# A change to a kernel

A Trainium2 kernel in raw Bass. Each change is traced through the code before it is run; then its result is given, and at the end why.

## The inputs

The reference program's inputs, by name, type and shape:

~~~text
x: float32 [128, 64, 256]
cond_2048: float32 [128, 512]
itok_S_0_1023: int32 [64]
mask_BxS_ik0: int32 [128, 64]
L0_cond_norm_scale: float32 [256]
L0_cond_norm_bias: float32 [256]
L0_cond_Wq: float32 [256, 256]
L0_cond_bq: float32 [256]
L0_cond_Wk: float32 [256, 256]
L0_cond_bk: float32 [256]
L0_cond_Wv: float32 [256, 256]
L0_cond_bv: float32 [256]
L0_cond_film_emb_W: float32 [512, 512]
L0_cond_film_emb_b: float32 [512]
L0_cond_film_norm_scale: float32 [256]
L0_cond_film_norm_bias: float32 [256]
L0_cond_film_out_W: float32 [256, 256]
L0_cond_film_out_b: float32 [256]
L1_cond_W_ada: float32 [512, 768]
L1_cond_b_ada: float32 [768]
L1_cond_gamma: float32 [256]
L1_cond_beta: float32 [256]
L1_cond_W_in: float32 [256, 1024]
L1_cond_conv_w: float32 [512, 1, 4]
L1_cond_conv_b: float32 [512]
L1_cond_W_xp: float32 [512, 96]
L1_cond_W_dt: float32 [64, 512]
L1_cond_b_dt: float32 [512]
L1_cond_A_log: float32 [512, 16]
L1_cond_D_param: float32 [512]
L1_cond_W_out: float32 [512, 256]
~~~

## The kernel

This version passes the check below. Parts that the changes do not touch are left out, as marked.

~~~python
from contextlib import ExitStack
import concourse.bass as bass
from concourse import mybir
ALU = mybir.AluOpType
ACT = mybir.ActivationFunctionType
AX = mybir.AxisListType
F32 = mybir.dt.float32
I32 = mybir.dt.int32
P = 128
BATCH, STEPS, D = 128, 64, 256
COND = 512
HEADS = 16
DH = D // HEADS
FB = D // P
TILES = BATCH * STEPS // P
SEQS = P // STEPS
DI, DS, DTR, TAPS = 512, 16, 64, 4
CB = DI // P
KC = COND // P
T = 4
CHUNKS = STEPS // T
TOK = T * P
ITEMS = DS * T
GROUP = 4
HALF = T // 2
BLOCK = GROUP * HALF
BLOCKS = ITEMS // BLOCK
HTOK = HALF * P
DECAY_BANKS = 4
ON_SCALAR = (1, 3, 5, 16, 26, 36, 45, 47, 49, 51, 53, 55, 57, 59, 61, 63)
RING = 8
LAG = 5
EPS = 1e-5
XRING = 10
AHEAD = 2
# ... lines 36 to 41 stand in the diff
    x_tok = x.rearrange("b t f -> (b t) f")
    mask_flat = mask.rearrange("b t -> (b t)")
    resid = nc.dram_tensor("resid", (BATCH * STEPS, D), F32, kind="Internal").ap()
    normed = nc.dram_tensor("normed", (BATCH * STEPS, D), F32, kind="Internal").ap()
    ssm_out = nc.dram_tensor("ssm_out", (BATCH, STEPS, D), F32, kind="Internal").ap()
    resid_seq = resid.rearrange("(b t) f -> b t f", t=STEPS)
    normed_seq = normed.rearrange("(b t) f -> b t f", t=STEPS)
    with ExitStack() as ctx:
        def sem(name):
            return ctx.enter_context(nc.semaphore(name))
        def sb(name, shape, stack=ctx, dt=F32):
            return stack.enter_context(nc.sbuf_tensor(name, shape, dt))
# ... lines 54 to 59 stand in the diff
        eye_sum = sb("eye_sum", [P, 2 * DS])
        w_out = sb("w_out", [P, CB, D])
        d_diag = sb("d_diag", [P, CB, P])
        decay_rate = sb("decay_rate", [P, CB, DS])
        taps = sb("taps", [P, CB, TAPS])
        col = sb("col", [P, 32])
        conv_bias, dt_bias, d_col = (col[:, 4 * i:4 * i + 4] for i in range(3))
        ns_col, nb_col, bk_col, fns_col, fnb_col = (col[:, 12 + 2 * i:14 + 2 * i] for i in range(5))
        fb_col = col[:, 22:26]
        mod_scale = sb("mod_scale", [P, D])
        mod_shift = sb("mod_shift", [P, D])
        mod_gate = sb("mod_gate", [P, D])
        attn_mem = ExitStack()
        xt = sb("xt", [P, XRING, D], attn_mem)
# ... lines 74 to 90 left out
        mask_i = sb("mask_i", [STEPS, P], attn_mem, I32)
        mask_f = sb("mask_f", [STEPS, P], attn_mem)
        keep = sb("keep", [P, TILES], attn_mem)
        order_i = sb("order_i", [1, STEPS], attn_mem, I32)
        order_f = sb("order_f", [1, 2, STEPS], attn_mem)
        mask_bc = sb("mask_bc", [P, MRING, P], attn_mem, I32)
# ... lines 97 to 108 left out
        kT = sb("kT", [P, 2, FB * SEQS, STEPS], attn_mem)
# ... lines 110 to 119 left out
        x1 = sb("x1", [P, 2, D], attn_mem)
        xh = sb("xh", [P, 2, D], attn_mem)
        attn_mem.close()
        ssm_mem = ExitStack()
        xg = sb("xg", [P, T, D], ssm_mem)
        hT = sb("hT", [P, FB, TOK], ssm_mem)
        raw = sb("raw", [P, CB, (TAPS - 1) * P + TOK], ssm_mem)
        tmp = sb("tmp", [P, CB, TOK], ssm_mem)
        dtrT = sb("dtrT", [P, TOK], ssm_mem)
        xs, dtT, dtx, zs = ([None, None] for _ in range(4))
        for par in range(2):
            xs[par] = sb(f"xs{par}", [P, CB, TOK], ssm_mem)
            dtT[par] = sb(f"dtT{par}", [P, CB, TOK], ssm_mem)
# ... lines 133 to 149 stand in the diff
        y_bank = bank[0:HALF]
        dec_bank = bank[2:2 + DECAY_BANKS]
        side_bank = bank[6:8]
        s_x = [sem(f"x_loaded{i}") for i in range(XRING)]
        s_mk = [sem(f"mask_row_loaded{i}") for i in range(MRING)]
        s_cols = sem("columns_loaded")
        s_attn_w = sem("attention_weights_loaded")
        s_cond = sem("conditioning_loaded")
        s_ssm_w = sem("mamba_weights_loaded")
        s_pool = sem("pool_constants")
        s_const = sem("constants_done")
        s_ve = sem("vector_setup")
        s_ae = sem("scalar_setup")
# ... lines 163 to 170 left out
        S = {n: sem(n) for n in names}
# ... lines 172 to 174 left out
        def apart(eng):
            eng.sem_inc(s_apart, 1)
        def later(eng, s, tile, need=1):
            eng.wait_ge(s, tile + need)
        def reuse(eng, s, tile, slots):
            if tile >= slots:
                eng.wait_ge(s, tile + (1 - slots))
        def attention_iterations(eng, iteration):
# ... lines 183 to 193 left out
        s_xs, s_zs = sem("xs_ready"), sem("zs_ready")
        s_softexp, s_dt = sem("softplus_steps"), sem("dt_ready")
        s_dtxT = sem("dt_times_x")
        s_decay = sem("decay_ready")
        s_turned = sem("decay_turned")
        s_kept = sem("state_decayed")
        s_state = sem("state_updated")
        s_scaled_p = sem("state_scaled_gpsimd")
        s_scaled_a = sem("state_scaled_scalar")
        s_summed = sem("scaled_state_summed")
        s_skip = sem("skip_term_added")
        s_gated = sem("y_gated")
        s_yo = sem("y_rows_ready")
# ... lines 207 to 214 stand in the diff
        s_log0 = sem("first_softplus_logs")
        s_carry0 = sem("first_conv_carry_vector")
        s_tap_v = sem("second_chunk_taps_added_vector")
        s_out = sem("out_stored")
        B1, B2, B3 = ITEMS, 2 * ITEMS, 3 * ITEMS
        def at(start, *slots):
            return tuple(start + s for s in slots)
        SLOTS = {"dtr": at(B1, 13, 14), "out1": at(B3, 9, 10, 11), "dt0": at(B1, 18), "z0": at(B1, 16, 17),
                 "bcT": at(B1, 20, 21), "dt1": at(B1, 23), "bc": at(B1, 24, 25), "z1": at(B1, 28, 29),
                 "dt2": at(B1, 27), "z2": at(B1, 32, 33), "dt3": at(B1, 31), "z3": at(B1, 35, 36),
                 "h0": at(0, 38), "h1": at(0, 39), "u0": at(0, 43, 44), "u1": at(0, 46, 48), "u2": at(0, 50, 52),
                 "u3": at(0, 54, 55), "out0": at(B2, 60, 61, 63),
                 "x0": at(B1, 57), "x1": at(B1, 59), "x2": at(B2, 2), "x3": at(B2, 5)}
# ... lines 228 to 230 left out
        MOVE_AFTER = {"dtr": 2, "bcT": 2}
        X_COPY = tuple(SLOTS[f"x{t}"][0] + 1 for t in range(T))
        MODULATE, CARRY, LN = at(0, 14, 18), B1 + 9, B1 + 36
        SOFTPLUS = at(B1, *range(39, 39 + 2 * CB))
        ROWS = {"out1": B3 + 12, "out0": B3 + 0}
        BODIES = range(CHUNKS + 1)
        FIRST = [(0, "h0"), (0, "h1"), (0, "u0"), (0, "u1"), (0, "u2"), (0, "u3"), (1, "h0"), (1, "h1"), (1, "u0"),
                 (1, "u1"), (0, "z0"), (0, "z1"), (0, "dtr"), (0, "dt0"), (0, "dt1"), (1, "u2"), (0, "dt2"), (0, "bcT"),
                 (0, "dt3"), (1, "u3"), (0, "bc"), (0, "z2"), (0, "z3"), (0, "x0"), (0, "x1")]
        FIRST_SIDES = [(k, job) for k, job in FIRST if job[0] != "z"]
        BY_VECTOR = [(k, job) for k, job in FIRST if (k, job) in ((1, "u2"), (1, "u3")) or job[0] == "z"]
        def chunk_at(c, i, position):
            k = c + 2 - position // ITEMS
            return k if position % ITEMS == i and 0 <= k < CHUNKS else None
        SEQUENCE = {(job, k): n for n, (k, job) in enumerate(FIRST_SIDES)}
        COMPLETED = {(job, k): n for n, (k, job) in enumerate(FIRST)}
        for c in BODIES:
            for i in range(ITEMS):
                for job in SLOTS:
                    first, last = chunk_at(c, i, SLOTS[job][0]), chunk_at(c, i, SLOTS[job][-1])
                    if first is not None:
                        SEQUENCE[job, first] = len(SEQUENCE)
# ... lines 253 to 256 left out
        def side_of(k, job):
            if job[0] == "z" and k == 0:
                return dec_bank[int(job[1])]
            return side_bank[side_turn(k, job)[0]]
        def filled(eng, k, job):
            eng.wait_ge(s_side_filled, COMPLETED[job, k] + 1)
        def moved(eng, k, job):
            b, turn = side_turn(k, job)
            eng.wait_ge(s_side_moved[b], turn + 1)
        def side_free(eng, k, job):
            b, turn = side_turn(k, job)
            if turn > 0:
                eng.wait_ge(s_side_moved[b], turn)
        def reached(eng, s, value):
            if value > 0:
                eng.wait_ge(s, value)
# ... lines 273 to 279 left out
        def taps_of(k):
            return POOL_TAPS if k != 1 else [(m, j) for m, j in POOL_TAPS if m >= HALF]
        def taps_to(k):
            return sum(len(taps_of(p)) for p in range(k))
        def taps_added(eng, k):
            eng.wait_ge(s_tapadd, taps_to(k + 1))
            if k == 1:
                eng.wait_ge(s_tap_v, HALF * (TAPS - 1))
        def softplus_steps(k):
            return k * (CB + 1) - (k > 0)
        def scanned(c):
            return 0 <= c < CHUNKS
        def item_of(i):
            block, k = i // BLOCK, i % BLOCK
            return block % (DS // GROUP) * GROUP + k % GROUP, block // (DS // GROUP) * HALF + k // GROUP
        def index_of(n, t):
# ... lines 296 to 318 stand in the diff
                eng.wait_ge(s_xh_out[q], 16 * TILES // 2 + 16)
        def mamba_sync(sp):
            attention_over(sp)
            sp.wait_ge(s_step, 5)
            def gather(c):
                for t in range(T):
                    row = sp.value_load(order[0:1, bass.ds(c * T + t, 1)], min_val=0, max_val=STEPS - 1)
                    sp.dma_start(gathered(c)[:, t:t + 1, :], normed_seq[:, bass.ds(row, 1), :]).then_inc(s_xg1 if c == 1 else s_xg, 16)
            gather(0)
            gather(1)
# ... lines 329 to 365 stand in the diff
        def mamba_gpsimd(gp):
# ... lines 367 to 372 stand in the diff
                    gp.tensor_tensor(gathered(c), gathered(c), mod_scale[:, None, :].to_broadcast([P, T, D]),
                                     ALU.mult).then_inc(s_modulated, 1)
                else:
                    gp.wait_ge(s_modulated, modulations(c) + 1)
                    gp.tensor_tensor(gathered(c), gathered(c), mod_shift[:, None, :].to_broadcast([P, T, D]),
                                     ALU.add).then_inc(s_modulated, 1)
            def scale_state(c, i):
                dst, h, cn = scaling(gp, c, i)
                apart(gp)
                gp.tensor_scalar(dst, h, cn, 1.0, ALU.mult, ALU.mult).then_inc(s_scaled_p, 1)
            def add_tap(k, which, step):
                m, j = POOL_TAPS[which]
                if (m, j) not in taps_of(k):
# ... lines 386 to 388 left out
                if step == 0:
                    if j == 0:
                        gp.wait_ge(s_tap0, k * CB + m + 1)
                    reached(gp, s_tapadd, done)
                    apart(gp)
                    gp.tensor_scalar(tap[:, :], raw[:, m, j * P:j * P + TOK], taps[:, m, j:j + 1], 1.0,
                                     ALU.mult, ALU.mult).then_inc(s_tapmul, 1)
                else:
                    gp.wait_ge(s_tapmul, done + 1 - len(POOL_TAPS))
                    gp.tensor_tensor(x, x, tap[:, :], ALU.add).then_inc(s_tapadd, 1)
            def softplus_times_x(k, m, step):
                v = dtT[k % 2][:, m, :]
                if step == 0:
                    gp.wait_ge(s_softexp, softplus_steps(k + 1))
                    gp.tensor_tensor(v, v, tmp[:, m, :], ALU.add).then_inc(s_dt, 1)
                else:
                    gp.wait_ge(s_dt, k * CB + m + 1)
                    gp.tensor_tensor(tmp[:, m, :], v, xs[k % 2][:, m, :], ALU.mult).then_inc(s_dtxT, 1)
            def carry(k):
                taps_added(gp, k)
                apart(gp)
# ... lines 410 to 417 stand in the diff
                        add_tap(k, step // 2, step % 2)
                k = chunk_at(c, i, CARRY)
                if k is not None:
                    carry(k)
                for step, position in enumerate(MODULATE):
                    k = chunk_at(c, i, position)
                    if k is not None:
                        modulate(k, step)
                for step, position in enumerate(SOFTPLUS):
                    k = chunk_at(c, i, position)
                    if k is not None:
                        softplus_times_x(k, step // 2, step % 2)
            gp.wait_ge(s_modulated, modulations(1))
            for step in range(2):
                modulate(1, step)
            for which, (m, j) in enumerate(POOL_TAPS):
                if m == HALF:
                    for step in range(2):
                        add_tap(1, which, step)
            for c in BODIES:
                for i in range(ITEMS):
                    slot(c, i)
        def mamba_tensor(pe):
# ... lines 441 to 443 left out
            def turn_decay(c, i):
                n, t = item_of(i)
                pe.wait_ge(s_decay, (c * BLOCKS + i // BLOCK) * GROUP * CB + n % GROUP * CB + CB)
                reached(pe, s_state, c * ITEMS + i + 1 - DECAY_BANKS)
                if c == 0 and i < DECAY_BANKS:
                    pe.wait_ge(s_z0, i + 1)
                for m in range(CB):
                    mm = pe.transpose(dec_bank[i % DECAY_BANKS][:, m * P:(m + 1) * P],
                                      decay[:, i // BLOCK % 2, n % GROUP, m, t % HALF * P:(t % HALF + 1) * P],
                                      ident[:, :])
                mm.then_inc(s_turned, 1)
            def sum_state(c, i):
                n, t = item_of(i)
                scaled_item(pe, c, i)
                for m in range(CB):
                    mm = pe.matmul(y_bank[t % HALF][:, m * P:(m + 1) * P], scaled[:, i % RING, m * P:(m + 1) * P],
# ... lines 460 to 462 left out
            def skip_term(c, t):
                if t == 0:
                    pe.wait_ge(s_xs, c + 1)
                reached(pe, s_gated, c * T + t - HALF + 1)
                for m in range(CB):
                    mm = pe.matmul(y_bank[t % HALF][:, m * P:(m + 1) * P], d_diag[:, m, :],
# ... lines 469 to 471 left out
            def fill(k, job, piece):
                pieces = len(SLOTS[job])
                side = side_of(k, job)
# ... lines 475 to 478 left out
                if kind == "out":
                    if piece == 0:
                        pe.wait_ge(s_gated, k * T + 2 * b + 2)
# ... lines 482 to 486 left out
                elif kind == "z":
                    mm = pe.matmul(side[:, :], w_in[:, piece, DI + b * P:DI + (b + 1) * P], hidden(k)[:, piece, :],
                                   start=(piece == 0), stop=(piece == FB - 1))
                elif kind == "h":
                    pe.wait_ge(s_modulated, FB + b + 1 if k == 0 else modulations(k + 1))
                    for t in range(T):
                        mm = pe.transpose(side[:, t * P:(t + 1) * P], gathered(k)[:, t, b * P:(b + 1) * P], ident[:, :])
                elif kind == "u":
                    if piece == 0:
                        moved(pe, k, "h1")
                    mm = pe.matmul(side[:, :], w_in[:, piece, b * P:(b + 1) * P], hidden(k)[:, piece, :],
# ... lines 498 to 504 left out
                elif kind == "bcT":
# ... lines 506 to 508 left out
                elif kind == "bc":
                    if piece == 0:
                        moved(pe, k, "bcT")
                    for t in (2 * piece, 2 * piece + 1):
                        mm = pe.matmul(side[:, t * 2 * DS:(t + 1) * 2 * DS], bcT[:, t * P:(t + 1) * P], eye_sum[:, :],
# ... lines 514 to 523 left out
            SKIPS = [index_of(0, t) + LAG - 1 for t in range(T)]
            def slot(c, i):
                if i + 2 < ITEMS:
                    if scanned(c):
                        turn_decay(c, i + 2)
                elif scanned(c + 1):
                    turn_decay(c + 1, i + 2 - ITEMS)
                if scanned(c) and i in SKIPS:
# ... lines 532 to 537 left out
                if i >= LAG and scanned(c):
                    sum_state(c, i - LAG)
                if i < LAG and scanned(c - 1):
                    sum_state(c - 1, i - LAG + ITEMS)
# ... lines 542 to 546 left out
            for c in BODIES:
                for i in range(ITEMS):
                    slot(c, i)
        def mamba_scalar(act):
            attention_over(act)
            act.wait_ge(s_ssm_w, 16 * 7)
            def make_decay(c, block, e):
                half, n, m = block // (DS // GROUP), block % (DS // GROUP) * GROUP + e // CB, e % CB
                reached(act, s_turned, c * ITEMS + (block - 2) * BLOCK + GROUP + e // CB + 1)
# ... lines 556 to 559 left out
            def move(k, job):
                filled(act, k, job)
                side = side_of(k, job)
                kind, b = (job[:-1], int(job[-1])) if job[-1].isdigit() else (job, 0)
                if kind == "z":
                    ins = act.activation(zs[k % 2][:, b, :], side[:, :], ACT.Copy)
                elif kind == "h":
                    ins = act.activation(hidden(k)[:, b, :], side[:, :], ACT.Copy)
                elif kind == "u":
# ... lines 569 to 572 left out
                    ins = act.activation(raw[:, b, (TAPS - 1) * P:], side[:, :], ACT.Copy)
                elif kind == "dtr":
                    ins = act.activation(dtrT[:, :], side[:, :], ACT.Copy)
                elif kind == "bcT":
                    ins = act.activation(bcT[:, :], side[:, :], ACT.Copy)
                elif kind == "bc":
                    ins = act.activation(bc[:, k % 2, :, :].rearrange("p a b -> p (a b)"),
                                         side[:, 0:T * 2 * DS], ACT.Copy)
                elif kind == "dt":
                    if b == 0:
                        reached(act, s_decay, (k - 1) * BLOCKS * GROUP * CB)
                    act.activation(dtT[k % 2][:, b, :], side[:, :], ACT.Relu, bias=dt_bias[:, b:b + 1])
                    ins = act.activation(tmp[:, b, :], side[:, :], ACT.Abs, bias=dt_bias[:, b:b + 1])
                ins.then_inc(s_side_moved[side_turn(k, job)[0]], 1)
                if kind == "u":
                    moved(act, k, job)
                    if b == 0:
                        reached(act, s_skip, (k - 1) * T)
# ... lines 591 to 604 left out
                if k == 0:
                    act.wait_ge(s_z0, CB)
                else:
                    for b in range(CB):
                        moved(act, k, f"z{b}")
                z = zs[k % 2][:, :, :].rearrange("p a b -> p (a b)")
                act.activation(z, z, ACT.Silu).then_inc(s_zs, 1)
            def softplus_log(k):
                act.wait_ge(s_softexp, softplus_steps(k) + CB)
                act.activation(flat, flat, ACT.Ln, bias=1.0).then_inc(s_softexp, 1)
            def slot(c, i):
                for e in (2 * (i % BLOCK), 2 * (i % BLOCK) + 1):
                    if i // BLOCK + 1 < BLOCKS:
                        if scanned(c):
# ... lines 619 to 627 stand in the diff
                    if k is not None and job[:3] != "out" and job[0] != "x":
                        move(k, job)
                for start, silu in ((SILU, silu_x), (SILU + B1, silu_z)):
                    k = chunk_at(c, i, start)
                    if k is not None:
                        silu(k)
                k = chunk_at(c, i, LN)
                if k is not None:
                    softplus_log(k)
            for k, job in FIRST:
                if job == "dtr":
                    silu_x(k)
                    act.activation(decay_rate[:, :, :], decay_rate[:, :, :], ACT.Exp).then_inc(s_prep_a, 1)
                    act.wait_ge(s_prep_a, 1)
# ... lines 642 to 650 left out
            for c in BODIES:
                for i in range(ITEMS):
                    slot(c, i)
            final_rows(act, 1)
        def mamba_vector(ve):
            attention_over(ve)
            def keep_state(c, i):
                n, t = item_of(i)
                h = state[:, n, :] if t % HALF == 0 else fresh[:, n % GROUP, :]
                ve.wait_ge(s_turned, c * ITEMS + i + 1)
                reached(ve, s_state, c * ITEMS + i + 1 - GROUP)
                ve.tensor_tensor(dec_bank[i % DECAY_BANKS][:, :], dec_bank[i % DECAY_BANKS][:, :], h, ALU.mult)\
                    .then_inc(s_kept, 1)
            def feed_state(c, i):
                n, t = item_of(i)
                if n == 0:
                    moved(ve, c, f"x{t}")
                ve.wait_ge(s_kept, c * ITEMS + i + 1)
                scaled_item(ve, c, i - (BLOCK if t % HALF == 0 else ITEMS // 2))
                ve.scalar_tensor_tensor(state_of(n, t), dtx[c % 2][:, t, :], bc[:, c % 2, t, n:n + 1],
                                        dec_bank[i % DECAY_BANKS][:, :], ALU.mult, ALU.add).then_inc(s_state, 1)
            def gate(c, t):
                if t == 0:
                    ve.wait_ge(s_zs, c + 1)
                ve.wait_ge(s_summed, c * ITEMS + index_of(DS - 1, t) + 1)
                z = zs[c % 2][:, :, t * P:(t + 1) * P]
                ve.tensor_tensor(z, y_bank[t % HALF][:, :].rearrange("p (a b) -> p a b", b=P), z, ALU.mult)\
                    .then_inc(s_gated, 1)
# ... lines 679 to 686 stand in the diff
                ve.sem_inc(s_yo, 1)
            def copy_x(k, t):
                filled(ve, k, f"x{t}")
                ve.tensor_copy(dtx[k % 2][:, t, :], side_of(k, f"x{t}")[:, :])\
                    .then_inc(s_side_moved[side_turn(k, f"x{t}")[0]], 1)
            def two_slots(c, i):
                if scanned(c):
                    keep_state(c, i)
                    keep_state(c, i + 1)
                for t in range(T):
                    if scanned(c - 1) and t >= HALF and i == index_of(0, t) + 2 - ITEMS // 2:
                        gate(c - 1, t)
                    if scanned(c) and t < HALF and i == index_of(0, t) + 2 + ITEMS // 2:
                        gate(c, t)
                if scanned(c):
# ... lines 702 to 705 left out
                for s in (i, i + 1):
                    for t in range(T):
# ... lines 708 to 714 left out
            def first_modulation():
                blocks = [xg[:, :, b * P:(b + 1) * P] for b in range(FB)]
                ve.wait_ge(s_xg, 16 * T)
                for b, g in enumerate(blocks):
                    ve.tensor_tensor(g, g, mod_scale[:, None, b * P:(b + 1) * P].to_broadcast([P, T, P]), ALU.mult)\
                        .then_inc(s_modulated, 1)
                for b, g in enumerate(blocks):
                    ve.wait_ge(s_modulated, b + 1)
                    ve.tensor_tensor(g, g, mod_shift[:, None, b * P:(b + 1) * P].to_broadcast([P, T, P]), ALU.add)\
                        .then_inc(s_modulated, 1)
            def first_taps(k, m, s_added):
                x = xs[k][:, m, :]
                ve.wait_ge(s_tap0, k * CB + m + 1)
                for j in range(TAPS - 1):
                    done = m * (TAPS - 1) + j
                    reached(ve, s_added, done)
                    ve.scalar_tensor_tensor(x, raw[:, m, j * P:j * P + TOK], taps[:, m, j:j + 1], x, ALU.mult, ALU.add)\
                        .then_inc(s_added, 1)
            def first_carry(m):
                ve.wait_ge(s_tapadd, (m + 1) * (TAPS - 1))
                ve.tensor_copy(raw[:, m, 0:(TAPS - 1) * P], raw[:, m, TOK:TOK + (TAPS - 1) * P]).then_inc(s_carry0, 1)
            def first_move(k, job):
                b, side = int(job[1]), side_of(k, job)
                filled(ve, k, job)
                if job[0] == "z":
                    ve.tensor_copy(zs[k][:, b, :], side[:, :]).then_inc(s_z0, 1)
                else:
# ... lines 742 to 745 left out
                    ve.tensor_scalar(xs[k][:, b, :], raw[:, b, (TAPS - 1) * P:], taps[:, b, TAPS - 1:TAPS],
                                     conv_bias[:, b:b + 1], ALU.mult, ALU.add).then_inc(s_tap0, 1)
            def first_softplus():
                for m in range(CB):
                    v = dtT[0][:, m, :]
                    ve.wait_ge(s_log0, m + 1)
                    ve.tensor_tensor(v, v, tmp[:, m, :], ALU.add).then_inc(s_dt, 1)
# ... lines 753 to 756 left out
            for m in range(CB):
                first_taps(0, m, s_tapadd)
                if m < HALF:
                    first_carry(m)
            for m in range(HALF, CB):
                first_carry(m)
            for m in range(HALF):
                first_taps(1, m, s_tap_v)
            for k, job in BY_VECTOR:
                if job == "z2":
                    first_softplus()
                first_move(k, job)
            copy_x(0, 0)
            ve.wait_ge(s_zeroed, 1)
# ... lines 771 to 782 stand in the diff
                for dst, src in ((ns_col, norm_scale), (nb_col, norm_bias), (bk_col, bk),
                                 (fns_col, film_norm_scale), (fnb_col, film_norm_bias), (fb_col, film_b),
                                 (conv_bias, conv_b), (dt_bias, b_dt), (d_col, D_param)):
                    sp.dma_start(dst, src.rearrange("(c p) -> p c", p=P)).then_inc(s_cols, 16)
            sp.dma_start(cond_s[:, :], cond).then_inc(s_cond, 16)
            sp.dma_start(film_w[:, :, :], film_W.rearrange("(c p) n -> p c n", p=P)).then_inc(s_cond, 16)
            sp.dma_start(ada_w[:, :, :], W_ada.rearrange("(c p) n -> p c n", p=P)).then_inc(s_cond, 16)
            sp.dma_start(b_mod[:, :], b_ada.rearrange("(a n) -> a n", a=1)).then_inc(s_cond, 16)
            sp.dma_start(gamma_bc[:, :], gamma.rearrange("(a n) -> a n", a=1).to_broadcast([P, D])).then_inc(s_cond, 16)
            sp.dma_start(beta_bc[:, :], beta.rearrange("(a n) -> a n", a=1).to_broadcast([P, D])).then_inc(s_cond, 16)
            sp.dma_start(mask_i[:, :], mask_flat.rearrange("(k p) -> k p", p=P)).then_inc(s_cond, 16)
            sp.dma_start(order_i[:, :], itok.rearrange("(a n) -> a n", a=1)).then_inc(s_cond, 16)
            for dst, src in ((w_qv[:, :, 0:D], Wq), (w_qv[:, :, D:2 * D], Wv), (w_k[:, :, :], Wk),
# ... lines 796 to 799 left out
            def load(k):
                reuse(sp, S["x1_ready"], k, XRING)
                apart(sp)
                sp.dma_start(xt[:, k % XRING, :], x_tok[k * P:(k + 1) * P, :]).then_inc(s_x[k % XRING], 16)
                reuse(sp, S["mneg_ready"], k, MRING)
                apart(sp)
# ... lines 806 to 808 left out
            def iteration(j, stages):
# ... lines 810 to 812 left out
                if 7 in stages:
                    k = j - 7
                    later(sp, S["xh_ready"], k)
                    apart(sp)
                    sp.dma_start(normed[k * P:(k + 1) * P, :], xh[:, k % 2, :]).then_inc(s_xh_out[k % 2], 16)
                if 6 in stages:
                    k = j - 6
                    later(sp, S["x1_ready"], k)
                    apart(sp)
                    sp.dma_start(resid[k * P:(k + 1) * P, :], x1[:, k % 2, :]).then_inc(s_x1_out[k % 2], 16)
                if j == 3:
                    for dst, src in ((w_in[:, :, :], W_in), (w_xp[:, :, :], W_xp), (w_out[:, :, :], W_out)):
# ... lines 825 to 832 left out
        def _(gp):
# ... lines 834 to 850 left out
            def iteration(j, stages):
                done = [n for n, stage in enumerate((1, 5, 7)) if stage in stages]
                if done:
                    p, n = (j - 1) % 2, slice(done[0], done[-1] + 1)
                    for norm in done:
                        later(gp, S[("x_meanvar", "y_meanvar", "x1_meanvar")[norm]], j - (1, 5, 7)[norm])
                    apart(gp)
                    gp.tensor_scalar(rstd[:, n, p, 1:2], mv[:, n, p, 1:2], EPS, None, ALU.add).then_inc(S["var_plus"], 1)
# ... lines 859 to 863 left out
                if 3 in stages:
# ... lines 865 to 867 left out
                    gp.tensor_tensor(kk, kk, krec[:, :, None].to_broadcast([P, FB * SEQS, STEPS]), ALU.mult)\
                        .then_inc(S["k_normed"], 1)
                if 5 in stages:
                    k = j - 5
                    reuse(gp, S["ynT_ready"], k, 1)
                    apart(gp)
                    normalise(yn[:, :], yt[:, :], 1, k % 2, "y_norm")
                if 7 in stages:
                    k = j - 7
                    gp.wait_ge(s_xh_out[k % 2], 16 * (k // 2) + 16)
                    apart(gp)
                    normalise(xh[:, k % 2, :], x1[:, k % 2, :], 2, k % 2, "xh_ready")
                if 0 in stages:
                    gp.wait_ge(s_mk[j % MRING], 16 * (j // MRING) + 16)
                    reuse(gp, S["k_biased"], j, MRING)
                    apart(gp)
                    gp.tensor_scalar(mneg[:, j % MRING, :], mask_bc[:, j % MRING, :], 1.0, -1e30,
                                     ALU.is_equal, ALU.mult).then_inc(S["mneg_ready"], 1)
                if 2 in stages:
# ... lines 887 to 889 left out
                    gp.tensor_tensor(x, x, b_fo[:, :], ALU.add).then_inc(S["x_biased"], 1)
# ... lines 891 to 893 left out
        def _(pe):
# ... lines 895 to 900 left out
            pe.transpose(bank[1][:, 0:TILES], mask_f[:, :], ident[0:STEPS, 0:STEPS]).then_inc(s_pe, 1)
# ... lines 902 to 915 left out
            def heads_product(k, q):
                rows = slice(q * STEPS, (q + 1) * STEPS)
# ... lines 918 to 921 left out
            def iteration(j, stages):
# ... lines 923 to 954 left out
                if 4 in stages:
# ... lines 956 to 958 left out
                    for i in range(4):
                        q, h = i // FB, i % FB
                        mm = pe.matmul(b_y[q * STEPS:(q + 1) * STEPS, h * P:(h + 1) * P],
                                       kq[:, k % 2, D + h * P + q * STEPS:D + h * P + (q + 1) * STEPS],
# ... lines 963 to 994 left out
        def _(act):
# ... lines 996 to 999 left out
            def iteration(j, stages):
                if 1 in stages:
# ... lines 1002 to 1004 left out
                    for c in range(FB):
                        ins = act.activation(xnT[:, k % 2, c, :], b_xT[:, c * P:(c + 1) * P], ACT.Identity,
                                             scale=ns_col[:, c:c + 1], bias=nb_col[:, c:c + 1])
                    ins.then_inc(S["xnT_ready"], 1)
# ... lines 1009 to 1026 left out
                if 5 in stages:
# ... lines 1028 to 1030 left out
                    for c in range(FB):
                        for q in range(SEQS):
                            a, b = c * P + q * STEPS, k * SEQS + q
                            ins = act.activation(fu[:, a:a + STEPS], b_ynT[:, a:a + STEPS], ACT.Identity,
                                                 scale=film_s[:, c, b:b + 1], bias=film_t[:, c, b:b + 1])
                    ins.then_inc(S["film_in"], 1)
# ... lines 1037 to 1042 left out
        def _(ve):
            for q in range(2):
                for stored in (s_x1_out[q], s_xh_out[q], s_y_out[q]):
                    ve.sem_inc(stored, 16)
            ve.wait_ge(s_ae, 1)
            ve.scalar_tensor_tensor(cond_t[:, :], cond_t[:, :], 1.0, cond_s[:, :], ALU.add, ALU.mult)\
                .then_inc(s_step, 1)
            ve.wait_ge(s_step, 1)
            ve.tensor_scalar(cond_s[:, :], cond_t[:, :], 0.5, None, ALU.mult).then_inc(s_ve, 1)
            ve.tensor_scalar(mask_f[:, :], mask_i[:, :], 1.0, None, ALU.not_equal).then_inc(s_ve, 1)
            ve.tensor_copy(order_f[:, 0, :], order_i[:, :]).then_inc(s_step, 1)
            ve.wait_ge(s_step, 2)
            ve.tensor_scalar(order_f[:, 1, :], order_f[:, 0, :], 0.0, float(STEPS), ALU.is_lt, ALU.mult)\
                .then_inc(s_step, 1)
            ve.wait_ge(s_step, 3)
            ve.tensor_tensor(order_f[:, 0, :], order_f[:, 0, :], order_f[:, 1, :], ALU.add).then_inc(s_step, 1)
# ... lines 1059 to 1064 stand in the diff
            ve.wait_ge(s_cols, 16 * 9)
            for m in range(CB):
                ve.tensor_scalar(d_diag[:, m, :], ident[:, :], d_col[:, m:m + 1], 1.0, ALU.mult, ALU.mult)\
                    .then_inc(s_prep, 1)
            ve.tensor_reduce(eye_sum[:, :], ident[:, :].rearrange("p (g e) -> p e g", e=2 * DS), AX.X, ALU.add)\
                .then_inc(s_prep, 1)
            ve.wait_ge(s_pe, 3)
            for c in range(FB):
                ve.tensor_scalar(film_s[:, c, :], bank[2][:, c * P:(c + 1) * P], fb_col[:, c:c + 1], 1.0,
                                 ALU.add, ALU.add).then_inc(s_step, 1)
                ve.tensor_scalar(film_t[:, c, :], bank[2][:, (2 + c) * P:(3 + c) * P], fb_col[:, 2 + c:3 + c], None,
                                 ALU.add).then_inc(s_step, 1)
            ve.wait_ge(s_step, 10)
            for c in range(FB):
                ve.scalar_tensor_tensor(film_t[:, c, :], film_s[:, c, :], fnb_col[:, c:c + 1], film_t[:, c, :],
                                        ALU.mult, ALU.add).then_inc(s_step, 1)
# ... lines 1081 to 1085 left out
            ve.scalar_tensor_tensor(mod_scale[:, :], bank[3][:, D:2 * D], 1.0, gamma_bc[:, :], ALU.add, ALU.mult)\
                .then_inc(s_step, 1)
            ve.scalar_tensor_tensor(mod_shift[:, :], bank[3][:, D:2 * D], 1.0, beta_bc[:, :], ALU.add, ALU.mult)\
# ... lines 1089 to 1091 left out
            ve.tensor_tensor(mod_shift[:, :], bank[3][:, 0:D], mod_shift[:, :], ALU.add).then_inc(s_step, 1)
# ... lines 1093 to 1099 left out
            def row_meanvar(norm, k, stats_done, used, meanvar_done):
                later(ve, S[stats_done], k)
                reuse(ve, S[used], k, 2)
                apart(ve)
# ... lines 1104 to 1106 left out
            def iteration(j, stages):
# ... lines 1108 to 1110 left out
                if 3 in stages:
                    later(ve, S["q_exp"], k3)
                    reuse(ve, S["q_rec"], k3, 1)
                    ve.tensor_reduce(qsum[:, :], by_head(qe[:, k3 % 2, :]), AX.X, ALU.add).then_inc(S["q_sum"], 1)
                    later(ve, S["k_exp"], k3)
                    reuse(ve, S["k_rec"], k3, 1)
                    ve.tensor_reduce(ksum[:, :], kT[:, k3 % 2, :, :], AX.X, ALU.add).then_inc(S["k_sum"], 1)
# ... lines 1118 to 1122 left out
                if 2 in stages:
# ... lines 1124 to 1126 left out
                    for c in range(FB):
                        ins = ve.scalar_tensor_tensor(kk[:, c * SEQS:(c + 1) * SEQS, :].rearrange("p a b -> p (a b)"),
                                                      b_kT[:, c * P:(c + 1) * P], bk_col[:, c:c + 1],
                                                      mneg[:, k2 % MRING, :], ALU.add, ALU.add)
                    ins.then_inc(S["k_biased"], 1)
# ... lines 1132 to 1134 left out
                if 1 in stages:
# ... lines 1136 to 1138 left out
                    apart(ve)
# ... lines 1140 to 1152 left out
                if 6 in stages:
                    later(ve, S["film_tanh"], k6)
                    reuse(ve, S["proj_ready"], k6, 1)
                    ve.scalar_tensor_tensor(fs[:, :, :].rearrange("p a b -> p (a b)"), fth[:, :], 1.0, fu[:, :],
                                            ALU.add, ALU.mult).then_inc(S["film_act"], 1)
                if 2 in stages:
                    later(ve, S["qv_ready"], k2)
                    reuse(ve, S["v_ready"], k2, 1)
                    ve.tensor_tensor(qv[:, :], b_qvp[:, :], b_qv[:, :], ALU.add).then_inc(S["qv_biased"], 1)
                if 2 in stages:
                    later(ve, S["k_max"], k2)
                    ve.tensor_tensor(kk, kk, kmax[:, :, None].to_broadcast([P, FB * SEQS, STEPS]), ALU.subtract)\
# ... lines 1165 to 1177 left out
                if 6 in stages:
                    later(ve, S["proj_ready"], k6)
                    ve.wait_ge(s_x1_out[k6 % 2], 16 * (k6 // 2) + 16)
                    reuse(ve, S["xh_ready"], k6, 2)
                    later(ve, S["x_biased"], k6)
                    ve.tensor_tensor(x1[:, k6 % 2, :], b_fo_ps[:, 0:D], xt[:, k6 % XRING, :], ALU.add)\
                        .then_inc(S["x1_ready"], 1)
                if 4 in stages:
                    later(ve, S["y_scaled"], k4)
                    row_stats(yt[:, :], 1, k4, "y_stats", "y_meanvar")
                if 6 in stages:
                    later(ve, S["x1_ready"], k6)
                    row_stats(x1[:, k6 % 2, :], 2, k6, "x1_stats", "x1_meanvar")
                if 4 in stages:
                    row_meanvar(1, k4, "y_stats", "y_norm", "y_meanvar")
# ... lines 1193 to 1198 stand in the diff
        'L0_cond_film_emb_W', 'L0_cond_film_emb_b', 'L0_cond_film_norm_scale', 'L0_cond_film_norm_bias',
        'L0_cond_film_out_W', 'L0_cond_film_out_b', 'L1_cond_W_ada', 'L1_cond_b_ada', 'L1_cond_gamma',
        'L1_cond_beta', 'L1_cond_W_in', 'L1_cond_conv_w', 'L1_cond_conv_b', 'L1_cond_W_xp', 'L1_cond_W_dt',
        'L1_cond_b_dt', 'L1_cond_A_log', 'L1_cond_D_param', 'L1_cond_W_out']
_OUTS = [((BATCH, STEPS, D), 'float32')]
def kernel(**inputs):
    import numpy as _np
    import concourse.bacc as _bacc
    from concourse import mybir as _mybir
    from concourse.bass_utils import run_bass_kernel_spmd as _run
    nc = _bacc.Bacc("TRN2", target_bir_lowering=False, num_devices=1, dynamic_dma_scratch_size=8192)
    arrays, args = {}, []
    for name in _INS:
# ... lines 1212 to 1219 left out
    got = tuple(r.results[0][f"out_{i}_dram"] for i in range(len(_OUTS)))
    return got[0]
~~~

## The check

Each version is built for the chip and then run in the instruction-level simulator with its race detector on. The run must end, and the outputs must be finite and agree with the reference within bounds. A version can fail by a data race, a semaphore race, a deadlock, NaN or inf, wrong values, a read of memory that it has not written, or a refusal by the build. The simulator fills memory that was never written with NaN and refuses most reads of bytes that still belong to an earlier tile.

## Change 1, to the kernel above

~~~diff
--- before.py
+++ after.py
@@ -36,6 +36,10 @@
 MRING = 4
 STAGES = 8
 FIN = 8
+LATE = 3 * HALF
+STAGE = 2
+STAGES_IN = STEPS // STAGE
+ON_SCALAR_LAST = tuple(sorted(ON_SCALAR + (12, 20, 24, 28, 30, 32, 38, 40, 44)))
 def build(nc, x, cond, itok, mask, norm_scale, norm_bias, Wq, bq, Wk, bk, Wv, bv,
           film_W, film_b, film_norm_scale, film_norm_bias, film_out_W, film_out_b,
           W_ada, b_ada, gamma, beta, W_in, conv_w, conv_b, W_xp, W_dt, b_dt, A_log, D_param, W_out, out):
@@ -54,6 +58,7 @@
         ident = sb("ident", [P, P])
         ones_row = sb("ones_row", [1, P])
         order = sb("order", [1, STEPS], dt=I32)
+        late_order = sb("late_order", [1, STEPS], dt=I32)
         w_in = sb("w_in", [P, FB, 2 * DI])
         w_xp = sb("w_xp", [P, CB, DTR + 2 * DS])
         w_dt = sb("w_dt", [P, DI])
@@ -133,17 +138,16 @@
             dtx[par] = sb(f"dtx{par}", [P, T, DI], ssm_mem)
             zs[par] = sb(f"zs{par}", [P, CB, TOK], ssm_mem)
         bc = sb("bc", [P, 2, T, 2 * DS], ssm_mem)
-        tap = sb("tap", [P, TOK], ssm_mem)
-        bcT = sb("bcT", [P, TOK], ssm_mem)
+        tap_bcT = sb("tap_bcT", [P, 2, TOK], ssm_mem)
+        tap, bcT = tap_bcT[:, 0, :], tap_bcT[:, 1, :]
         decay = sb("decay", [P, 2, GROUP, CB, HTOK], ssm_mem)
         scaled = sb("scaled", [P, RING, DI], ssm_mem)
         state = sb("state", [P, DS, DI], ssm_mem)
         fresh = sb("fresh", [P, GROUP, DI], ssm_mem)
-        yo = sb("yo", [P, 2, 2, D], ssm_mem)
+        yo = sb("yo", [P, T, D], ssm_mem)
         ssm_mem.close()
         end_mem = ExitStack()
         fin_r = sb("fin_r", [P, STEPS, D], end_mem)
-        fin_y = sb("fin_y", [P, STEPS, D], end_mem)
         end_mem.close()
         bank = [ctx.enter_context(nc.psum_tensor(f"bank{i}", [P, 512], F32)) for i in range(8)]
         b_xT, b_qvp, b_kT, b_kq, b_at, b_y, b_ynT, b_fo_ps = bank
@@ -207,8 +211,12 @@
         s_y_out = [sem(f"y_rows_stored{i}") for i in range(2)]
         s_prep = sem("mamba_constants")
         s_prep_a = sem("mamba_constants_scalar")
-        s_fin_r = sem("final_resid_loaded")
-        s_fin_y = [sem(f"final_y_loaded{i}") for i in range(STEPS // FIN)]
+        s_fin_r = [sem(f"final_resid_loaded{i}") for i in range(STEPS // FIN)]
+        s_staged = [sem(f"early_rows_staged{i}") for i in range(2)]
+        s_early = sem("early_rows_added_gpsimd")
+        s_late0 = sem("late_rows_zeroed_in_dram")
+        s_late_zero = sem("late_zero_row")
+        s_late_order = sem("late_order_steps")
         s_sum = sem("final_sum")
         s_zeroed = sem("state_zeroed")
         s_z0 = sem("first_z_copied")
@@ -296,23 +304,39 @@
             return (t // HALF * (DS // GROUP) + n // GROUP) * BLOCK + t % HALF * GROUP + n % GROUP
         def state_of(n, t):
             return fresh[:, n % GROUP, :] if t % HALF == 0 else state[:, n, :]
-        def scalings(on_scalar, i):
-            return sum((k in ON_SCALAR) == on_scalar for k in range(i))
+        def on_scalar_of(c):
+            return ON_SCALAR_LAST if c == CHUNKS - 1 else ON_SCALAR
+        def scalings(on_scalar, c, i):
+            return sum((k in on_scalar_of(c)) == on_scalar for k in range(i))
         def scaled_item(eng, c, i):
             if i < 0:
                 c, i = c - 1, i + ITEMS
             if c < 0:
                 return
-            on_scalar = i in ON_SCALAR
+            on_scalar = i in on_scalar_of(c)
             eng.wait_ge(s_scaled_a if on_scalar else s_scaled_p,
-                        c * scalings(on_scalar, ITEMS) + scalings(on_scalar, i) + 1)
+                        c * scalings(on_scalar, 0, ITEMS) + scalings(on_scalar, c, i) + 1)
         def scaling(eng, c, i):
             n, t = item_of(i)
-            if scalings(i in ON_SCALAR, i) == 0:
+            if scalings(i in on_scalar_of(c), c, i) == 0:
                 moved(eng, c, "bc")
             eng.wait_ge(s_state, c * ITEMS + i + 1)
             reached(eng, s_summed, c * ITEMS + i + 1 - RING)
             return scaled[:, i % RING, :], state_of(n, t), bc[:, c % 2, t, DS + n:DS + n + 1]
+        def stored_before(k, q):
+            return 16 + 16 * min(k, CHUNKS - 1 - q)
+        def yo_rows(k, q):
+            late_first = 1 + (k - (CHUNKS - 1)) * T + HALF * q + LATE - T
+            if late_first > 0:
+                return late_rows[:, late_first:late_first + HALF, :]
+            return yo[:, HALF * q:HALF * q + HALF, :]
+        late_rows = w_in[:, :, :].rearrange("p a (r f) -> p (a r) f", f=D)
+        stage = [tap_bcT[:, b, :].rearrange("p (r f) -> p r f", f=D) for b in range(2)]
+        EARLY_SLOTS = tuple(13 + g * 48 // STAGES_IN for g in range(STAGES_IN))
+        def loaded_order(table, first, count, engine, most):
+            return nc.values_load_multi_w_load_instructions(
+                table[0:1, first:first + count], engines=[engine], min_val=0, max_val=most,
+                skip_runtime_bounds_check_because="VectorE has clamped the table to this range")[1]
         def attention_over(eng):
             for q in range(2):
                 eng.wait_ge(s_x1_out[q], 16 * TILES // 2 + 16)
@@ -329,37 +353,53 @@
             filled(sp, 0, "h1")
             apart(sp)
             gather(2)
+            sp.wait_ge(s_zeroed, 2)
+            apart(sp)
+            for a, b in ((STEPS - LATE, STEPS - T), (STEPS - T, STEPS)):
+                sp.dma_start(ssm_out[:, a:b, :], yo[:, 0:b - a, :]).then_inc(s_late0, 16)
             def store_rows(c, q):
                 sp.wait_ge(s_yo, c * 2 + q + 1)
                 apart(sp)
-                sp.dma_start(ssm_out[:, bass.ds(c * T + 2 * q, 2), :], yo[:, q, :, :]).then_inc(s_y_out[q], 16)
+                sp.dma_start(ssm_out[:, bass.ds(c * T + 2 * q, 2), :], yo_rows(c, q)).then_inc(s_y_out[q], 16)
+            def stage_rows():
+                sp.wait_ge(s_late0, 32)
+                for q in range(2):
+                    sp.wait_ge(s_y_out[q], stored_before(CHUNKS, q))
+                filled(sp, CHUNKS - 1, "bc")
+                for g in range(STAGES_IN):
+                    if g * STAGE % FIN == 0:
+                        rows_f = loaded_order(order, g * STAGE, FIN, mybir.EngineType.SP, STEPS - 1)
+                    rows_g = rows_f[g * STAGE % FIN:][:STAGE]
+                    reached(sp, s_early, g - 1)
+                    apart(sp)
+                    for r in range(STAGE):
+                        sp.dma_start(stage[g % 2][:, r:r + 1, :], ssm_out[:, bass.ds(rows_g[r], 1), :])\
+                            .then_inc(s_staged[g % 2], 16)
             def prefetch_resid():
                 sp.wait_ge(s_state, (CHUNKS - 1) * ITEMS)
                 sp.wait_ge(s_summed, (CHUNKS - 1) * ITEMS)
                 moved(sp, CHUNKS - 1, "x3")
                 for g in range(STEPS // FIN):
+                    if g == STEPS // FIN - 2:
+                        filled(sp, CHUNKS - 2, "out1")
+                        apart(sp)
                     sp.dma_start(fin_r[:, g * FIN:(g + 1) * FIN, :], resid_seq[:, g * FIN:(g + 1) * FIN, :])\
-                        .then_inc(s_fin_r, 16)
+                        .then_inc(s_fin_r[g], 16)
             for c in BODIES:
-                if scanned(c - 1):
+                if scanned(c - 1) and c - 1 < CHUNKS - 2:
                     store_rows(c - 1, 1)
                 if c == CHUNKS - 1:
                     prefetch_resid()
+                    stage_rows()
                 if c + 3 < CHUNKS:
                     filled(sp, c + 2, "h1")
                     apart(sp)
                     gather(c + 3)
-                if scanned(c):
+                if scanned(c) and c < CHUNKS - 1:
                     store_rows(c, 0)
             final_rows(sp, 0)
             sp.wait_ge(s_out, 16 * (STEPS // FIN))
         def final_rows(eng, first):
-            for q in range(2):
-                eng.wait_ge(s_y_out[q], 16 * CHUNKS + 16)
-            for g in range(first, STEPS // FIN, 2):
-                for t in range(g * FIN, (g + 1) * FIN):
-                    row = eng.value_load(order[0:1, t:t + 1], min_val=0, max_val=STEPS - 1)
-                    eng.dma_start(fin_y[:, t:t + 1, :], ssm_out[:, bass.ds(row, 1), :]).then_inc(s_fin_y[g], 16)
             for g in range(first, STEPS // FIN, 2):
                 eng.wait_ge(s_sum, g + 1)
                 eng.dma_start(out[:, g * FIN:(g + 1) * FIN, :], fin_r[:, g * FIN:(g + 1) * FIN, :]).then_inc(s_out, 16)
@@ -367,6 +407,14 @@
             attention_over(gp)
             gp.memset(raw[:, :, 0:(TAPS - 1) * P], 0.0).then_inc(s_carried, 1)
             gp.memset(state[:, :, :], 0.0).then_inc(s_zeroed, 1)
+            gp.memset(yo[:, :, :], 0.0).then_inc(s_zeroed, 1)
+            def add_early(g):
+                gp.wait_ge(s_fin_r[g * STAGE // FIN], 16)
+                gp.wait_ge(s_staged[g % 2], 16 * STAGE * (g // 2 + 1))
+                if g == 0:
+                    gp.memset(late_rows[:, 0:1, :], 0.0).then_inc(s_late_zero, 1)
+                acc = fin_r[:, g * STAGE:(g + 1) * STAGE, :]
+                gp.tensor_tensor(acc, acc, stage[g % 2], ALU.add).then_inc(s_early, 1)
             def modulate(c, step):
                 if step == 0:
                     gp.wait_ge(s_xg1 if c == 1 else s_xg, max(c, 1) * 16 * T)
@@ -410,8 +458,11 @@
                 gp.tensor_copy(raw[:, :, 0:(TAPS - 1) * P], raw[:, :, TOK:TOK + (TAPS - 1) * P])\
                     .then_inc(s_carried, 1)
             def slot(c, i):
-                if scanned(c) and i not in ON_SCALAR:
+                if scanned(c) and i not in on_scalar_of(c):
                     scale_state(c, i)
+                for g in range(STAGES_IN):
+                    if c == CHUNKS - 1 and i == EARLY_SLOTS[g]:
+                        add_early(g)
                 for step, position in enumerate(POOL_TAP_SLOTS):
                     k = chunk_at(c, i, position)
                     if k is not None:
@@ -619,9 +670,9 @@
                             make_decay(c, i // BLOCK + 1, e)
                     elif scanned(c + 1):
                         make_decay(c + 1, 0, e)
-                if i < 2 and scanned(c - 1) and i - 2 + ITEMS in ON_SCALAR:
+                if i < 2 and scanned(c - 1) and i - 2 + ITEMS in on_scalar_of(c - 1):
                     scale_state(c - 1, i - 2 + ITEMS)
-                if i >= 2 and scanned(c) and i - 2 in ON_SCALAR:
+                if i >= 2 and scanned(c) and i - 2 in on_scalar_of(c):
                     scale_state(c, i - 2)
                 for job in SLOTS:
                     k = chunk_at(c, i, SLOTS[job][-1] + MOVE_AFTER.get(job, 1))
@@ -679,8 +730,12 @@
             def rows(k, job):
                 q = int(job[-1])
                 filled(ve, k, job)
-                ve.wait_ge(s_y_out[q], k * 16 + 16)
-                ve.tensor_tensor(yo[:, q, :, :], side_of(k, job)[:, :].rearrange("p (a b) -> p a b", b=D),
+                if k == 0:
+                    ve.wait_ge(s_late0, 32)
+                if k == CHUNKS - 1 or (k, q) == (CHUNKS - 2, 1):
+                    filled(ve, CHUNKS - 1, "z3")
+                ve.wait_ge(s_y_out[q], stored_before(k, q))
+                ve.tensor_tensor(yo_rows(k, q), side_of(k, job)[:, :].rearrange("p (a b) -> p a b", b=D),
                                  mod_gate[:, None, :].to_broadcast([P, 2, D]), ALU.mult)\
                     .then_inc(s_side_moved[side_turn(k, job)[0]], 1)
                 moved(ve, k, job)
@@ -771,12 +826,15 @@
             for c in BODIES:
                 for i in range(0, ITEMS, 2):
                     two_slots(c, i)
-            ve.wait_ge(s_fin_r, 16 * (STEPS // FIN))
+            ve.wait_ge(s_early, STAGES_IN)
+            ve.wait_ge(s_late_zero, 1)
+            ve.wait_ge(s_yo, 2 * CHUNKS)
             for g in range(STEPS // FIN):
-                rows_g = slice(g * FIN, (g + 1) * FIN)
-                ve.wait_ge(s_fin_y[g], 16 * FIN)
-                ve.tensor_tensor(fin_r[:, rows_g, :], fin_r[:, rows_g, :], fin_y[:, rows_g, :], ALU.add)\
-                    .then_inc(s_sum, 1)
+                late = loaded_order(late_order, g * FIN, FIN, mybir.EngineType.DVE, LATE)
+                for r in range(FIN):
+                    row = fin_r[:, g * FIN + r:g * FIN + r + 1, :]
+                    ins = ve.tensor_tensor(row, row, late_rows[:, bass.ds(late[r], 1), :], ALU.add)
+                ins.then_inc(s_sum, 1)
         @block.sync
         def _(sp):
             with nc.allow_non_contiguous_dma(reason="short per-feature vectors"):
@@ -1059,6 +1117,11 @@
             ve.wait_ge(s_step, 4)
             ve.tensor_scalar(order[:, :], order_f[:, 0, :], 0.0, float(STEPS - 1), ALU.max, ALU.min)\
                 .then_inc(s_step, 1)
+            ve.tensor_scalar(order_f[:, 1, :], order_f[:, 0, :], float(STEPS - 1), float(LATE + 1 - STEPS), ALU.min, ALU.add)\
+                .then_inc(s_late_order, 1)
+            ve.wait_ge(s_late_order, 1)
+            ve.tensor_scalar(late_order[:, :], order_f[:, 1, :], 0.0, float(LATE), ALU.max, ALU.min)\
+                .then_inc(s_late_order, 1)
             ve.wait_ge(s_pe, 2)
             ve.tensor_copy(keep[:, :], bank[1][:, 0:TILES]).then_inc(s_step, 1)
             ve.wait_ge(s_pool, 7)
@@ -1193,6 +1256,7 @@
                 if 6 in stages:
                     row_meanvar(2, k6, "x1_stats", "xh_ready", "x1_meanvar")
             attention_iterations(ve, iteration)
+            ve.wait_ge(s_late_order, 2)
             mamba_vector(ve)
 _INS = ['x', 'cond_2048', 'itok_S_0_1023', 'mask_BxS_ik0', 'L0_cond_norm_scale', 'L0_cond_norm_bias',
         'L0_cond_Wq', 'L0_cond_bq', 'L0_cond_Wk', 'L0_cond_bk', 'L0_cond_Wv', 'L0_cond_bv',
~~~

### Trace

1. The hunks, in order.
- Constants: LATE = 3*2 = 6, STAGE = 2, STAGES_IN = 32, ON_SCALAR_LAST with 16 + 9 = 25 items.
- `late_order` [1, 64] int32 is added. `tap` and `bcT` become halves of `tap_bcT`; `yo` becomes [P, 4, D]; `fin_y` goes.
- Semaphores: `s_fin_r` becomes eight; `s_staged` (two), `s_early`, `s_late0`, `s_late_zero` and `s_late_order` are new; `s_fin_y` goes.
- Scaling counts take the chunk. `stored_before`, `yo_rows`, `late_rows` (a view of `w_in`), `stage` and `loaded_order` are new.
- SP: zeroes six rows of `ssm_out`, skips the last three stores, stages rows, waits inside the prefetch.
- GpSimd: memsets `yo`, runs `add_early`. ScalarE: chunk-dependent scaling set.
- VectorE: new waits in `rows`, a final add with dynamic rows, the `late_order` set-up.

2. Space. Persistent bytes: ident 512, ones_row 512, order 256, late_order 256, w_in 8192, w_xp 1536, w_dt 2048, eye_sum 128, w_out 4096, d_diag 2048, decay_rate 256, taps 64, col 128, mod 3072: 23104. The mamba set: xg 4096, hT 4096, raw 14336, tmp 8192, dtrT 2048, two parities 65536, bc 1024, tap_bcT 4096, decay 32768, scaled 16384, state 32768, fresh 8192, yo 4096: 197632. The total is 220736. The Trainium skill gives 224 KiB active per partition less the descriptor scratch; with `dynamic_dma_scratch_size=8192` that is 221184. It fits by a few hundred bytes. The attention set moves by 256 bytes; its total cannot be formed.

3. Late indices. `w_in` is 2 x 1024 = 8 rows of 256. `yo_rows`: late_first = 3 + 4(k-15) + 2q. For (15,0) it is 3, for (15,1) 5, for (14,1) 1, for (14,0) -1, hence `yo`. Steps 58..63 land in rows 1..6. `late_order` is min(order,63) - 57 clamped to 0..6: 58 gives 1, 63 gives 6, 57 gives 0. They agree. The first new op overwrites `order_f[:, 1, :]`, whose earlier reader ended before `ve.wait_ge(s_step, 4)`; the second waits for `s_late_order` 1, and the register loads come after `s_late_order` 2.

4. Does anything still read `w_in` when it is overwritten? Its last readers are the chunk-15 "u" and "z" matmuls; z3 sits at B1+35,36, body 14. VectorE waits `filled(ve, CHUNKS - 1, "z3")` for (14,1) and chunk 15. The row-0 memset on GpSimd names no such wait, but it follows `s_staged`, and SP stages only after `moved(sp, CHUNKS - 1, "x3")`, whose fill is B2+5, body 15, later in the PE queue. The skill says matmuls complete in program order. Closed.

5. `yo` and `s_late0`. The memset is the second `s_zeroed` increment; SP waits for 2, then two DMAs read `yo` rows 0:2 and 0:4 into steps 58..59 and 60..63. `rows` at k = 0 waits `s_late0` 32 before either half is rewritten. Later uses go through `stored_before`.

6. Store counts. SP now stores q0 for c = 0..14 (15 stores) and q1 for 0..13 (14). With the seed of 16 the ends are 256 and 240. `stored_before(16, q)` is 16 + 16*15 = 256 and 16 + 16*14 = 240. (15,0) asks 256, (15,1) and (14,1) ask 240. All are reachable, and store (14,0) is issued in body 14, before `stage_rows`.

7. The removed `store_rows(14, 1)` held a wait for `s_yo` 30 before the prefetch. What did it protect? `fin_r` is 64 KiB from the mamba base: groups 0..3 cover xg, hT, raw, tmp, dtrT; group 4 xs0, group 5 dtT0, group 6 dtx0, group 7 zs0. Chunk 14 uses parity 0. `s_state` 960 ends its decay and dtx0 reads; `s_summed` 960 ends skip terms on xs0. zs0 is still read by gates 2 and 3 of chunk 14 and by "out1" at body 15, slots 9..11. Before group 6 SP waits `filled(sp, CHUNKS - 2, "out1")`, which follows those gates. raw and tmp: GpSimd's carry of chunk 15 precedes its `softplus_times_x`, which feeds x3. Closed by the new wait.

8. Staging. `stage[0]` is `tap`, `stage[1]` is `bcT`. Chunk 15's taps precede its dt products, covered by x3; bcT's reader is "bc", covered by `filled(sp, CHUNKS - 1, "bc")`. For g = 0 and 1 `reached` is a no-op; g = 2 waits `s_early` 1, meaning add 0 has read slot 0; g = 31 waits 30, meaning add 29. Add g waits 32*(g//2+1): 32, 32, 64, ..., 512 at g = 31. No later DMA on that semaphore is issued before the add that frees its slot. All `ssm_out` rows read were stored (0..57) or zeroed (58..63), and no store follows.

9. Could GpSimd at slot 13 of body 15 block its own supplier? SP needs PE to finish "out1" at slot 11. PE at slot 11 sums item 6, scaled by GpSimd at slot 6, and gates of chunk 14 need only sums made in slots 0..4. No supplier needs GpSimd beyond slot 13. The slots 13 + g*48//32 are distinct, 13 to 59, all below 64. No cycle.

10. Scaling split. Before chunk 15 each chunk counts 16 on ScalarE and 48 on GpSimd; chunk 15 counts 25 and 39. `scaled_item` uses c times the old count plus the count in chunk c, after fixing a negative i, so bases agree. First items stay 1 (ScalarE) and 0 (GpSimd), so `moved bc` still holds. ScalarE scales item i at slot i+2; item 32 needs decay block 4, made in slots 24..31. PE sums at i+5, so the ring of 8 is free. No cycle.

11. Final add. VectorE waits `s_early` 32, `s_late_zero` 1, `s_yo` 32; two rows jobs in 16 chunks give 32, each incremented after its `moved` wait. Rows 0..6 are written under that name. Shapes are [P, 1, 256], both inputs start at partition 0. `s_sum` rides on the last of eight adds; the skill calls VectorE's queue strict FIFO. `final_rows` drops the `s_y_out` waits with the loads that needed them, and `s_sum` guards `fin_r`. `loaded_order` rests on a builder method whose body is not printed; its table, range and engine fit.

12. Forecast: no fault was found. The riskiest new access is the prefetch into zs0's bytes without the old store's wait; `filled(sp, CHUNKS - 2, "out1")` closes it. What remains open is the thin margin and the unprinted loader. A pass is expected.

Verdict before the run: it passes the check (chance of passing: 83 in 100).

### Result

The version passed the check. It also gave the right result on a Trainium2 chip.

## Why change 1 passed

A near version failed with a data race:

~~~text
RaceCondition: Single-core race (core 0)
WRITE(fin_r) without proper synchronization with prior op READ(zs0) which is PE instruction #10690, but this WRITE is only synchronized with PE instructions through #10651. The current op is SDMA packets on HWDGE queue of SP (qSPDynamicHW) engines 0,1,2,3,4,5,6,7,8,9,10,11,12,13,14,15 (#389 on engine 0).
Prior Instruction I-23765 :  PE Matmult out=[dt.float32@bank7_set:[[512, 128], [1, 256]]] in=[dt.float32@w_out_set+512:[[1024, 128], [1, 256]], dt.float32@zs0_set+1280:[[2048, 128], [1, 128]]] start_tensor_calc=False stop_tensor_calc=False tile_size=(128, 128) tile_position=(0, 0) 
[cut]
~~~

From that version to this one:

~~~diff
--- before.py
+++ after.py
@@ -333,5 +333,5 @@
         late_rows = w_in[:, :, :].rearrange("p a (r f) -> p (a r) f", f=D)
         stage = [tap_bcT[:, b, :].rearrange("p (r f) -> p r f", f=D) for b in range(2)]
-        EARLY_SLOTS = tuple(8 + g * 52 // STAGES_IN for g in range(STAGES_IN))
+        EARLY_SLOTS = tuple(13 + g * 48 // STAGES_IN for g in range(STAGES_IN))
         def loaded_order(table, first, count, engine, most):
             return nc.values_load_multi_w_load_instructions(
@@ -381,4 +381,7 @@
                 moved(sp, CHUNKS - 1, "x3")
                 for g in range(STEPS // FIN):
+                    if g == STEPS // FIN - 2:
+                        filled(sp, CHUNKS - 2, "out1")
+                        apart(sp)
                     sp.dma_start(fin_r[:, g * FIN:(g + 1) * FIN, :], resid_seq[:, g * FIN:(g + 1) * FIN, :])\
                         .then_inc(s_fin_r[g], 16)
~~~

The prefetch could most easily have broken. `fin_r` overlays the mamba buffers: groups 0 to 3 cover 32 KiB (`xg` to `dtrT`), then group 4 is `xs0`, 5 `dtT0`, 6 `dtx0` and 7 `zs0`, 8192 bytes each. The passing kernel ran `store_rows(c - 1, 1)` before `prefetch_resid()`, and its `sp.wait_ge(s_yo, c * 2 + q + 1)` (30 for chunk 14) put the prefetch behind chunk 14's last "out1" product. The change drops that store, since those rows go to `late_rows`. The other waits, `s_state`, `s_summed` and `moved(sp, CHUNKS - 1, "x3")`, say nothing of "out1", which fills in slots 9 to 11 of body 15.

`filled(sp, CHUNKS - 2, "out1")` before group 6 restores the order. The near version lacks it. Its message names WRITE(fin_r) on SP's queue against a PE Matmult, #10690, reading `zs0_set+1280`, with the write synchronised only through #10651. Offset 1280 is 2*512 + 2*128, feature block 2 at t = 2: an "out1" operand, likely chunk 14's.

The rule is the message's: a DMA write needs an ordering after an earlier reader of its bytes. The near version also started `EARLY_SLOTS` at 8; that value with the new wait was not run.

The trace in hindsight. The forecast was right. Step 7 decided it: it asked what the removed store's `s_yo` 30 wait had protected, found group 7 on `zs0`, and closed it with `filled(sp, CHUNKS - 2, "out1")`, the line whose absence the near version's message shows. Recounts agree: 220736 bytes against 221184, store semaphores 256 and 240, `late_first` 3, 5, 1 and -1, and slots 13 to 59. Step 11 rested on the unprinted body of the register loader, and step 8's order of taps before dt products on left-out lines. The result settles the thin margin and the loader for this version, in the build, the simulator and the chip run.

To carry over. When a change removes a store whose wait stood before a prefetch into overlaid memory, list the readers which that wait had covered, and find the line that now orders the prefetch after each.
